# Expert-block pipeline of a fused cross-attention and mixture-of-experts kernel: handshake on the shared PSUM bank of the second matmul, step counts and peeled first trips

A Trainium2 kernel in raw Bass, reviewed for correctness before it was run.

## The reference

~~~python
import numpy as np
import jax
import jax.numpy as jnp
def _softmax(x, axis=-1):
    return jax.nn.softmax(x, axis=axis)
def _gelu(x):
    return jax.nn.gelu(x, approximate=True)
def _silu(x):
    return jax.nn.silu(x)
def _sigmoid(x):
    return jax.nn.sigmoid(x)
def _layernorm(x, axis=-1, eps=1e-05):
    m = jnp.mean(x, axis=axis, keepdims=True)
    v = jnp.var(x, axis=axis, keepdims=True)
    return (x - m) / jnp.sqrt(v + eps)
def _scatter_add(tgt, idx, src, axis=0):
    return tgt.at[idx].add(src)
def _segment_sum(src, seg, n):
    return jax.ops.segment_sum(src, seg, n)
kernel_name = 'mk_xattn_ffn_d1_seqx_r4_9c4b88'
def setup_inputs(seed: int=0):
    np.random.seed(seed)
    _w = jnp.asarray
    def _rec_inputs():
        import jax
        import jax.numpy as jnp
        _rk = jax.random.key(seed)
        x = -0.0002928 + 1 * jax.random.normal(jax.random.fold_in(_rk, 1), (2, 1024, 256), jnp.float32)
        _lenS = 1024 - jax.random.randint(jax.random.fold_in(_rk, 7), (2,), 0, max(1, 1024 // 4) + 1, jnp.int32)
        _lenS2 = 77 - jax.random.randint(jax.random.fold_in(_rk, 8), (2,), 0, max(1, 77 // 4) + 1, jnp.int32)
        _ctx_1024P = jax.random.normal(jax.random.fold_in(_rk, 11), (2, 16, 256), jnp.float32)
        _ctx_1024c = jax.random.dirichlet(jax.random.fold_in(_rk, 511), 0.3 * jnp.ones((16,), jnp.float32), (2, 77))
        _ctx_1024t = jnp.einsum('bsk,bkd->bsd', _ctx_1024c, _ctx_1024P)
        _ctx_1024t = _ctx_1024t * jax.lax.rsqrt(jnp.mean(jnp.square(_ctx_1024t)) + 1e-12) * 0.953939
        ctx_1024 = -0.000514642 + 1.00011 * (_ctx_1024t + 0.3 * jax.random.normal(jax.random.fold_in(_rk, 611), (2, 77, 256), jnp.float32))
        return (x, ctx_1024)
    x, ctx_1024 = _rec_inputs()
    def _L0_xattn_setup():
        import jax, jax.numpy as jnp
        import numpy as np
        EPS = 1e-06
        ROPE_THETA = 10000.0
        def _layernorm(x, w, b):
            mu = jnp.mean(x, axis=-1, keepdims=True)
            var = jnp.var(x, axis=-1, keepdims=True)
            return (x - mu) * jax.lax.rsqrt(var + EPS) * w + b
        def _apply_rope(q):
            b, h, s, d = q.shape
            inv_freq = 1.0 / ROPE_THETA ** (jnp.arange(0, d, 2, dtype=jnp.float32) / d)
            ang = jnp.arange(s, dtype=jnp.float32)[:, None] * inv_freq[None, :]
            cos = jnp.cos(ang)[None, None]
            sin = jnp.sin(ang)[None, None]
            qp = q.reshape(b, h, s, d // 2, 2)
            qe, qo = (qp[..., 0], qp[..., 1])
            out = jnp.stack([qe * cos - qo * sin, qe * sin + qo * cos], axis=-1)
            return out.reshape(b, h, s, d)
        key = jax.random.key(seed)
        ks = jax.random.split(key, 8)
        b, s1, s2, qdim, kdim, H = (2, 512, 256, 256, 256, 16)
        hd = qdim // H
        sc = 0.02
        return {'x': jax.random.normal(ks[0], (b, s1, qdim), jnp.float32), 'y': jax.random.normal(ks[1], (b, s2, kdim), jnp.float32), 'q_w': jax.random.normal(ks[2], (qdim, qdim), jnp.float32) * sc, 'q_b': jnp.zeros((qdim,), jnp.float32), 'kv_w': jax.random.normal(ks[3], (2 * qdim, kdim), jnp.float32) * sc, 'kv_b': jnp.zeros((2 * qdim,), jnp.float32), 'qn_w': jnp.ones((hd,), jnp.float32), 'qn_b': jnp.zeros((hd,), jnp.float32), 'kn_w': jnp.ones((hd,), jnp.float32), 'kn_b': jnp.zeros((hd,), jnp.float32), 'out_w': jax.random.normal(ks[4], (qdim, qdim), jnp.float32) * sc, 'out_b': jnp.zeros((qdim,), jnp.float32)}
    _L0_xattn_all = _L0_xattn_setup()
    _L0_xattn_in = {k: v for k, v in _L0_xattn_all.items() if k in ('q_w', 'q_b', 'kv_w', 'kv_b', 'qn_w', 'qn_b', 'kn_w', 'kn_b', 'out_w', 'out_b')}
    del _L0_xattn_all
    def _L0_ffn_setup():
        import jax, jax.numpy as jnp
        import numpy as np
        TOP_K = 2
        key = jax.random.key(seed)
        ks = jax.random.split(key, 6)
        B, S, D, F, E = (2, 512, 256, 1024, 8)
        sd = 1.0 / np.sqrt(D)
        sf = 1.0 / np.sqrt(F)
        return {'x': jax.random.normal(ks[0], (B, S, D), jnp.float32), 'gate_w': jax.random.normal(ks[1], (D, E), jnp.float32) * sd, 'w1': jax.random.normal(ks[2], (E, D, F), jnp.float32) * sd, 'b1': jax.random.normal(ks[3], (E, F), jnp.float32) * 0.01, 'w2': jax.random.normal(ks[4], (E, F, D), jnp.float32) * sf, 'b2': jax.random.normal(ks[5], (E, D), jnp.float32) * 0.01}
    _L0_ffn_all = _L0_ffn_setup()
    _L0_ffn_in = {k: v for k, v in _L0_ffn_all.items() if k in ('gate_w', 'w1', 'b1', 'w2', 'b2')}
    del _L0_ffn_all
    return {'x': x, 'ctx_1024': ctx_1024, 'L0_xattn_q_w': _L0_xattn_in['q_w'], 'L0_xattn_q_b': _L0_xattn_in['q_b'], 'L0_xattn_kv_w': _L0_xattn_in['kv_w'], 'L0_xattn_kv_b': _L0_xattn_in['kv_b'], 'L0_xattn_qn_w': _L0_xattn_in['qn_w'], 'L0_xattn_qn_b': _L0_xattn_in['qn_b'], 'L0_xattn_kn_w': _L0_xattn_in['kn_w'], 'L0_xattn_kn_b': _L0_xattn_in['kn_b'], 'L0_xattn_out_w': _L0_xattn_in['out_w'], 'L0_xattn_out_b': _L0_xattn_in['out_b'], 'L0_ffn_gate_w': _L0_ffn_in['gate_w'], 'L0_ffn_w1': _L0_ffn_in['w1'], 'L0_ffn_b1': _L0_ffn_in['b1'], 'L0_ffn_w2': _L0_ffn_in['w2'], 'L0_ffn_b2': _L0_ffn_in['b2']}
def reference(x, ctx_1024, L0_xattn_q_w, L0_xattn_q_b, L0_xattn_kv_w, L0_xattn_kv_b, L0_xattn_qn_w, L0_xattn_qn_b, L0_xattn_kn_w, L0_xattn_kn_b, L0_xattn_out_w, L0_xattn_out_b, L0_ffn_gate_w, L0_ffn_w1, L0_ffn_b1, L0_ffn_w2, L0_ffn_b2):
    import jax
    import jax.numpy as jnp
    def _L0_xattn_ref(x, y, q_w, q_b, kv_w, kv_b, qn_w, qn_b, kn_w, kn_b, out_w, out_b):
        import jax, jax.numpy as jnp
        import numpy as np
        EPS = 1e-06
        ROPE_THETA = 10000.0
        def _layernorm(x, w, b):
            mu = jnp.mean(x, axis=-1, keepdims=True)
            var = jnp.var(x, axis=-1, keepdims=True)
            return (x - mu) * jax.lax.rsqrt(var + EPS) * w + b
        def _apply_rope(q):
            b, h, s, d = q.shape
            inv_freq = 1.0 / ROPE_THETA ** (jnp.arange(0, d, 2, dtype=jnp.float32) / d)
            ang = jnp.arange(s, dtype=jnp.float32)[:, None] * inv_freq[None, :]
            cos = jnp.cos(ang)[None, None]
            sin = jnp.sin(ang)[None, None]
            qp = q.reshape(b, h, s, d // 2, 2)
            qe, qo = (qp[..., 0], qp[..., 1])
            out = jnp.stack([qe * cos - qo * sin, qe * sin + qo * cos], axis=-1)
            return out.reshape(b, h, s, d)
        b, s1, c = x.shape
        _, s2, _ = y.shape
        H = 16
        hd = c // H
        scale = hd ** (-0.5)
        q = (x @ q_w.T + q_b).reshape(b, s1, H, hd).transpose(0, 2, 1, 3)
        kv = (y @ kv_w.T + kv_b).reshape(b, s2, 2, H, hd).transpose(2, 0, 3, 1, 4)
        k, v = (kv[0], kv[1])
        q = _layernorm(q, qn_w, qn_b)
        k = _layernorm(k, kn_w, kn_b)
        q = _apply_rope(q) * scale
        attn = jnp.einsum('bhqd,bhkd->bhqk', q, k)
        attn = jax.nn.softmax(attn, axis=-1)
        o = jnp.einsum('bhqk,bhkd->bhqd', attn, v)
        o = o.transpose(0, 2, 1, 3).reshape(b, s1, c)
        return o @ out_w.T + out_b
    def _L0_ffn_ref(x, gate_w, w1, b1, w2, b2):
        import jax, jax.numpy as jnp
        import numpy as np
        TOP_K = 2
        B, S, D = x.shape
        T = B * S
        xf = x.reshape(T, D)
        gate_scores = jax.nn.softmax(xf @ gate_w, axis=-1)
        topk_scores, topk_idx = jax.lax.top_k(gate_scores, TOP_K)
        topk_scores = topk_scores / jnp.sum(topk_scores, axis=-1, keepdims=True)
        h = jax.nn.gelu(jnp.einsum('td,edf->etf', xf, w1) + b1[:, None, :], approximate=False)
        y = jnp.einsum('etf,efd->etd', h, w2) + b2[:, None, :]
        tok = jnp.arange(T)
        y_sel = y[topk_idx.T, tok[None, :]]
        out = jnp.einsum('kt,ktd->td', topk_scores.T, y_sel)
        return out.reshape(B, S, D)
    x = x + _L0_xattn_ref(_layernorm(x, axis=-1), ctx_1024, L0_xattn_q_w, L0_xattn_q_b, L0_xattn_kv_w, L0_xattn_kv_b, L0_xattn_qn_w, L0_xattn_qn_b, L0_xattn_kn_w, L0_xattn_kn_b, L0_xattn_out_w, L0_xattn_out_b)
    x = x + _L0_ffn_ref(_layernorm(x, axis=-1), L0_ffn_gate_w, L0_ffn_w1, L0_ffn_b1, L0_ffn_w2, L0_ffn_b2)
    return x
_drawn_inputs = setup_inputs
def setup_inputs(seed=0):
    import zlib
    import numpy as np
    out = dict(_drawn_inputs(seed))
    spreads = {'L0_xattn_q_b': (0.0, 0.318),
     'L0_xattn_kv_b': (0.0, 0.1),
     'L0_xattn_qn_w': (1.0, 0.6),
     'L0_xattn_qn_b': (0.0, 0.548),
     'L0_xattn_kn_w': (1.0, 0.6),
     'L0_xattn_kn_b': (0.0, 0.8),
     'L0_xattn_out_b': (0.0, 0.1)}
    factors = {'L0_ffn_b1': 8.0, 'L0_ffn_b2': 8.0}
    for name, (base, spread) in spreads.items():
        noise = np.random.default_rng([zlib.crc32(name.encode()), seed]).standard_normal(out[name].shape)
        drawn = base * np.exp(spread * noise) if base else spread * noise
        out[name] = jnp.asarray(drawn.astype(out[name].dtype))
    for name, factor in factors.items():
        out[name] = (out[name] * factor).astype(out[name].dtype)
    return out
~~~

## The kernel before

This version failed with a data race:

~~~text
PsumBankConflict: PSUM bank conflict (core 0): PE WRITE(bank2) and the earlier DVE READ(bank2) both use PSUM bank 2, partitions 0-31, and nothing orders them: the earlier instruction is DVE instruction #703 and engine PE is only synchronized with DVE instructions through #702. Two engines may not access one 2048-byte PSUM bank within the same 32-partition quadrant at the same time, reads included and whether or not their bytes overlap (here partitions 0-127 on DVE and 0-127 on PE): the bank is one single-ported RAM per partition and the hardware does not arbitrate. On trn2 the NEFF runs to completion and NRT reports TRAINIUM_NC_ERROR_TYPE_PSUM_COLLISION (NRT_EXEC_COMPLETED_WITH_ERR, code 1004), a colliding read can return corrupted data and a colliding Activation or DVE write is mostly dropped; measured for every pairing of a PE write, an Activation read or write and a DVE read or write in one block, clean across quadrants and across banks. Order the two with a semaphore wait, or put them on different banks. (neuron-cc's scheduler fences such pairs, in a pass concourse does not run; Tile serializes the accesses to each PSUM bank.)
Prior Instruction I-4110 : DVE TensorTensor out=[dt.float32@probs_set+3328:[[4096, 128], [1, 256]]] in=[dt.float32@bank2_set:[[512, 128], [1, 256]], dt.float32@probs_set:R[DVE_tmp_4115][[4096, 128], [1, 256]]] op=AluOpType.add  update:S[block_steps]++1
[cut]
~~~

Parts that the change does not touch are left out, as marked.

~~~python
from contextlib import ExitStack
import concourse.bass as bass
from concourse import mybir
F32 = mybir.dt.float32
BF16 = mybir.dt.bfloat16
I32 = mybir.dt.int32
ALU = mybir.AluOpType
ACT = mybir.ActivationFunctionType
AX = mybir.AxisListType
P = 128
BATCH, SEQ, D = 2, 1024, 256
KEYS = 77
HEADS, HD = 16, 16
EXPERTS, FF = 8, 1024
TOKENS = BATCH * SEQ
TILES = TOKENS // P
PAIRS = TILES // 2
PAIRS_B = PAIRS // BATCH
KD = D // P
KF = FF // P
HPC = HEADS // KD
BLOCKS = 2 * TOKENS // P + EXPERTS - 1
SLOTS = (EXPERTS - 1) * TOKENS + BLOCKS * P
ROWS = TOKENS + P
LN_EPS, HEAD_EPS = 1e-5, 1e-6
FRONT_STEPS = 27
NORM_STEPS = 4
OUTPUT_STEPS = 2
TAIL_STEPS = 4
ROUTE_STEPS = 18
BLOCK_STEPS = 3
W1_RING = 3
class Steps:
    def __init__(self, eng, sem, base=0):
        self.eng, self.sem, self.base, self.n = eng, sem, base, 0
    def __call__(self, ins):
        ins.then_inc(self.sem, 1)
        self.n += 1
    def sync(self):
        self.eng.wait_ge(self.sem, self.base + self.n)
def xattn_moe_kernel(nc, x, ctx_in, wqT, q_b, wkvT, kv_b, qn_w, qn_b, kn_w, kn_b, woT, out_b,
                     gate_w, w1, b1, w2, b2, c_ident, c_identb, c_upper, c_cos, c_sin, c_sel,
                     c_slots, c_tokens, c_expert, c_block, out):
    x_v = x.rearrange("b (t p) d -> p (b t) d", p=P)
    out_rows = out.rearrange("b s d -> (b s) d")
    slot_table = nc.dram_tensor("slot_table", (SLOTS, 2), I32).ap()
    xn2_rows = nc.dram_tensor("xn2_rows", (ROWS, D), F32).ap()
    acc_rows = nc.dram_tensor("acc_rows", (ROWS, D), F32).ap()
    with ExitStack() as ctx:
        def sb(name, shape, dt=F32):
            return ctx.enter_context(nc.sbuf_tensor(name, shape, dt))
        def sem(name):
            return ctx.enter_context(nc.semaphore(name))
        banks = [ctx.enter_context(nc.psum_tensor(f"bank{n}", [P, 512], F32)) for n in range(8)]
        front_bank, tail_bank = banks[0], banks[1]
        max_banks, score_banks, pv_banks = banks[2:4], banks[4:6], banks[6:8]
        max_ring = max_banks + score_banks
        hT_banks, y_bank, xg_bank = banks[6:8], banks[2], banks[0]
        ident, identb = sb("ident", [P, P]), sb("identb", [P, P], BF16)
        upper = sb("upper", [P, 2, P], BF16)
        sel = sb("sel", [2 * HEADS, HEADS, KEYS], BF16)
        cosw, sinw, ropeb = (sb(n, [P, TILES, HD]) for n in ("cosw", "sinw", "ropeb"))
        hw = sb("hw", [P, 4, HD])
        hws = sb("hws", [P, 2, HD])
        tokens = sb("tokens", [P, TILES], I32)
        expert = sb("expert", [P, 2 + 2 * EXPERTS, EXPERTS])
        blockid = sb("blockid", [1, BLOCKS])
        wq, wo = sb("wq", [P, KD, D]), sb("wo", [P, KD, D])
        bq, bo = sb("bq", [P, D]), sb("bo", [P, D])
        gw = sb("gw", [P, KD, EXPERTS])
        w1b = sb("w1b", [P, W1_RING, KD, FF])
        w2s = sb("w2s", [P, EXPERTS * KF, D])
        b1s = sb("b1s", [P, EXPERTS * KF])
        wsum = sb("wsum", [P, 2 * KD * HEADS + 2 * HEADS])
# ... lines 75 to 95 left out
        qTs = sb("qTs", [P, KD, 2 * P])
        mx = sb("mx", [P, 2, HEADS])
        m2 = sb("m2", [P, 2, 2, HEADS], BF16)
        mTs = sb("mTs", [2 * HEADS, 2 * P], BF16)
        rden = sb("rden", [P, 2, HEADS])
        on = sb("on", [P, 2, D])
        oTs = sb("oTs", [P, 2, KD, P])
        xn2 = sb("xn2", [P, 2, D])
        xn2Ts = sb("xn2Ts", [P, 2, KD, P])
        lsub, pg = sb("lsub", [P, 2, EXPERTS]), sb("pg", [P, 2, EXPERTS])
        ahead_of = sb("ahead_of", [P, 2, EXPERTS, 2 * EXPERTS])[:]
        rank = sb("rank", [P, 2, EXPERTS])
        gs = sb("gs", [P, 4, 2])
        top = sb("top", [P, 2, 2])
        onehot = sb("onehot", [P, 2, 2, EXPERTS])
        mask = sb("mask", [P, 2, EXPERTS], BF16)
        cum = sb("cum", [P, 3, EXPERTS], BF16)
        pos = sb("pos", [P, 2, EXPERTS])
        posk = sb("posk", [P, 2, 2, EXPERTS])
        slots = sb("slots", [P, 2, 2], I32)
        entry = sb("entry", [P, 2, 2, 2], I32)
        nblk, nblki = sb("nblk", [1, 2, EXPERTS]), sb("nblki", [1, 2, EXPERTS], I32)
        ge, gep = (buf[0:1, :, :].rearrange("p a n -> p (a n)")[:, 0:BLOCKS * (EXPERTS - 1)]
                   .rearrange("p (b e) -> p b e", b=BLOCKS) for buf in (qc, qs))
        metaf = (xn[0:1, :, :].rearrange("p a n -> p (a n)")[:, 0:3 * BLOCKS]
                 .rearrange("p (a n) -> p a n", a=3))
        meta = qTs[0:1, 1, 0:2 * BLOCKS].bitcast(I32).rearrange("p (a n) -> p a n", a=2)
        table = qTs[:, 0, 0:2 * BLOCKS].bitcast(I32).rearrange("p (n c) -> p n c", c=2)
        gidx, sidx = sb("gidx", [P, 1], I32), sb("sidx", [P, 1], I32)
        b2s = probs[:, 0:8, :]
        hTs = probs[:, 8:12, :].rearrange("p a (b n) -> p (a b) n", n=P)
        xg, yb, ys = probs[:, 12, :], probs[:, 13, :], probs[:, 14, :]
        xgTs = probs[:, 15, :].rearrange("p (k n) -> p k n", n=P)
        hbT = xall[:, 4:8, :].rearrange("p t (a n) -> p (t a) n", n=P)
        names = """const_in rope_in wq_in wkv_in wo_in ctx_in0 ctx_in1 x_first x_rest b1_in w2_in b2_in
            paced power_ready kvar_ready krs_ready xvar_ready xrs_ready
            x1var_ready x1rs_ready prep cT_done cTs_ready kv_done kc_ready ksq_done kz_ready kzT_done kzT_ready
            ctx_ready front_steps output_steps tail_steps route_steps xn_ready xT_done xnTs_ready q_done qc_ready qsq_done
            qr_ready qT_done qTs_ready  s_done max_done m2_ready mT_done mTs_ready
            st_done exp_done pv_done o_ready oT_done oTs_ready a_done x1_ready xn2_ready xn2_stored
            acc_stored xn2T_done xn2Ts_ready logits_done lsub_ready gexp_done mask_ready rank_done
            slots_ready padded scattered entries_written cum_ready count_done meta_steps meta_ready
            table_in idx_ready gathered xgT_done xgTs_ready hT_done hbT_ready
            gelu_done y_done block_steps y_ready sidx_ready added out_stored""".split()
        s = {n: sem(n) for n in names}
        w1_in = [sem(f"w1_in{n}") for n in range(W1_RING)]
        def settled(eng):
            eng.sem_inc(s["paced"], 1)
        def steps(eng, step):
            step(-1, 0, front=True, ahead=True)
            step(0, 0, front=True, back=True, ahead=True)
            step(1, 0, front=True, back=True, tail=True, ahead=True)
            with eng.Fori(2, PAIRS_B) as i:
                step(i, 0, front=True, back=True, tail=True, route=True, ahead=True)
            with eng.Fori(PAIRS_B, PAIRS - 2) as i:
                step(i, 1, front=True, back=True, tail=True, route=True, ahead=True)
            step(PAIRS - 2, 1, front=True, back=True, tail=True, route=True)
            step(PAIRS - 1, 1, back=True, tail=True, route=True)
            step(PAIRS, 1, tail=True, route=True)
            step(PAIRS + 1, 1, route=True)
        w1_v = w1.rearrange("e (k p) f -> p (e k) f", p=P)
        block = ctx.enter_context(nc.Block())
        @block.sync
        def _(sp):
            sp.dma_start(cin, ctx_in[0]).then_inc(s["ctx_in0"], 16)
            sp.dma_start(wkv, wkvT.rearrange("(k p) n -> p k n", p=P)).then_inc(s["wkv_in"], 16)
            sp.dma_start(ident[:], c_ident).then_inc(s["const_in"], 16)
            sp.dma_start(bkv, kv_b.partition_broadcast(KEYS)).then_inc(s["const_in"], 16)
            for n, v in enumerate((qn_w, qn_b, kn_w, kn_b)):
                sp.dma_start(hw[:, n, :], v.partition_broadcast(P)).then_inc(s["const_in"], 16)
            sp.dma_start(xall[:, 0:2, :], x_v[:, 0:2, :]).then_inc(s["x_first"], 16)
            sp.dma_start(wq[:], wqT.rearrange("(k p) n -> p k n", p=P)).then_inc(s["wq_in"], 16)
            sp.dma_start(bq[:], q_b.partition_broadcast(P)).then_inc(s["wq_in"], 16)
            sp.dma_start(cosw[:], c_cos.rearrange("(t p) n -> p t n", p=P)).then_inc(s["rope_in"], 16)
            sp.dma_start(sinw[:], c_sin.rearrange("(t p) n -> p t n", p=P)).then_inc(s["rope_in"], 16)
            sp.dma_start(identb[:], c_identb).then_inc(s["wo_in"], 16)
            sp.dma_start(sel[:], c_sel).then_inc(s["wo_in"], 16)
            sp.dma_start(xall[:, 2:TILES, :], x_v[:, 2:TILES, :]).then_inc(s["x_rest"], 16)
            sp.dma_start(wo[:], woT.rearrange("(k p) n -> p k n", p=P)).then_inc(s["wo_in"], 16)
            sp.dma_start(bo[:], out_b.partition_broadcast(P)).then_inc(s["wo_in"], 16)
            sp.dma_start(gw[:], gate_w.rearrange("(k p) n -> p k n", p=P)).then_inc(s["wo_in"], 16)
            sp.dma_start(upper[:], c_upper).then_inc(s["wo_in"], 16)
            sp.dma_start(tokens[:], c_tokens).then_inc(s["wo_in"], 16)
            sp.dma_start(expert[:], c_expert).then_inc(s["wo_in"], 16)
            sp.dma_start(blockid[:], c_block).then_inc(s["wo_in"], 16)
            sp.dma_start(slot_table, c_slots).then_inc(s["padded"], 16)
            sp.wait_ge(s["prep"], 1)
# ... lines 183 to 188 left out
            def step(i, b, front=False, back=False, tail=False, route=False, ahead=False):
                t = i - 1
                if tail:
                    sp.wait_ge(s["x1_ready"], 2 * t + 2)
                    sp.dma_start(
                        acc_rows[0:TOKENS, :].rearrange("(t p) d -> p t d", p=P)[:, bass.ds(2 * t, 2), :],
                        xall[:, bass.ds(2 * t, 2), :]).then_inc(s["acc_stored"], 16)
                    sp.wait_ge(s["xn2_ready"], 2 * t + 2)
                    sp.dma_start(
                        xn2_rows[0:TOKENS, :].rearrange("(t p) d -> p t d", p=P)[:, bass.ds(2 * t, 2), :],
                        xn2[:]).then_inc(s["xn2_stored"], 16)
            steps(sp, step)
            sp.wait_ge(s["pv_done"], 8 * PAIRS)
            sp.dma_start(b2s, b2.partition_broadcast(P)).then_inc(s["b2_in"], 16)
            def w1_load(n, place):
                e = sp.value_load(meta[0:1, 0, bass.ds(n, 1)], min_val=0, max_val=EXPERTS - 1)
                sp.dma_start(w1b[:, place, :, :], w1_v[:, bass.ds(KD * e, KD), :]).then_inc(w1_in[place], 16)
            def table_load(n):
                start = sp.value_load(meta[0:1, 1, bass.ds(n, 1)], min_val=0, max_val=SLOTS - P)
                sp.dma_start(table[:, bass.ds(n, 1), :],
                             slot_table[bass.ds(start, P), :].rearrange("p (a c) -> p a c", a=1)
                             ).then_inc(s["table_in"], 16)
                sp.wait_ge(s["table_in"], 16 * n + 16)
# ... lines 212 to 215 left out
            table_load(0)
            for n in range(1, W1_RING):
                w1_load(n, n)
            for n in range(1, W1_RING):
                table_load(n)
            with sp.Fori(0, BLOCKS // W1_RING - 1) as m:
                for place in range(W1_RING):
                    n = W1_RING * m + place
                    table_load(n + W1_RING)
                    sp.wait_ge(s["hT_done"], 2 * n + 2)
                    settled(sp)
                    w1_load(n + W1_RING, place)
            sp.wait_ge(s["added"], 16 * BLOCKS)
            sp.dma_start(out_rows.rearrange("(a r) d -> a (r d)", a=P),
                         acc_rows[0:TOKENS, :].rearrange("(a r) d -> a (r d)", a=P)
                         ).then_inc(s["out_stored"], 16)
            sp.wait_ge(s["out_stored"], 16)
        @block.gpsimd
        def _(pool):
# ... lines 235 to 238 left out
            def step(i, tail=False, route=False, ahead=False):
# ... lines 240 to 244 left out
                if route:
                    pool.wait_ge(s["slots_ready"], r + 1)
                    settled(pool)
                    for j in range(2):
                        for k in range(2):
                            nc.gpsimd.indirect_dma_start(
                                slot_table, bass.IndirectOffsetOnAxis(ap=slots[:, j, k:k + 1], axis=0),
                                entry[:, j, k, :], None).then_inc(s["scattered"], 16)
                    pool.wait_ge(s["scattered"], 64 * r + 64)
# ... lines 254 to 263 left out
            step(1, tail=True, ahead=True)
            with pool.Fori(2, PAIRS - 2) as i:
                step(i, tail=True, route=True, ahead=True)
            step(PAIRS - 2, tail=True, route=True)
# ... lines 268 to 270 left out
            def gather(n):
                pool.wait_ge(s["table_in"], 16 * n + 16)
                settled(pool)
                nc.gpsimd.tensor_copy(gidx[:], table[:, bass.ds(n, 1), 0]).then_inc(s["idx_ready"], 1)
                pool.wait_ge(s["idx_ready"], n + 1)
                settled(pool)
                nc.gpsimd.indirect_dma_start(
                    xg, None, xn2_rows, bass.IndirectOffsetOnAxis(ap=gidx[:, 0:1], axis=0)
                ).then_inc(s["gathered"], 16)
            def add_back(n):
                settled(pool)
                nc.gpsimd.indirect_dma_start(
                    acc_rows, bass.IndirectOffsetOnAxis(ap=sidx[:, 0:1], axis=0), ys, None,
                    compute_op=ALU.add).then_inc(s["added"], 16)
            pool.wait_ge(s["xn2_stored"], 16 + 16 * PAIRS)
            pool.wait_ge(s["acc_stored"], 16 + 16 * PAIRS)
            gather(0)
            for n in range(1, 3):
                pool.wait_ge(s["xgT_done"], n)
                gather(n)
            with pool.Fori(0, BLOCKS - 3) as n:
                pool.wait_ge(s["xgT_done"], n + 3)
                gather(n + 3)
                pool.wait_ge(s["y_ready"], n + 1)
                add_back(n)
            for n in range(BLOCKS - 3, BLOCKS):
                pool.wait_ge(s["y_ready"], n + 1)
                add_back(n)
        @block.scalar
        def _(act):
# ... lines 301 to 359 left out
            def gelu(n):
                for a in range(2):
                    act.wait_ge(s["hbT_ready"], 2 * n + a + 1)
                    nc.scalar.activation(hTs[:, 4 * a:4 * a + 4, :], hbT[:, 4 * a:4 * a + 4, :],
                                         ACT.Gelu).then_inc(s["gelu_done"], 1)
            gelu(0)
            with act.Fori(1, BLOCKS) as n:
                act.wait_ge(s["y_done"], n)
                gelu(n)
        @block.tensor
        def _(pe):
# ... lines 371 to 402 left out
            def scores(i, b, g):
                if g == 0:
                    pe.wait_ge(s["mTs_ready"], i + 1)
                if not (isinstance(i, int) and i == 0 and g < 2):
                    pe.wait_ge(s["exp_done"], 8 * i + g - 1)
                for a in range(2):
# ... lines 409 to 413 left out
            def values(i, b, g):
                pe.wait_ge(s["exp_done"], 8 * i + g + 1)
                if g == 0 and not (isinstance(i, int) and i == 0):
                    pe.wait_ge(s["o_ready"], 2 * i)
                for j in range(2):
# ... lines 419 to 423 left out
            def maxima(f, j):
# ... lines 425 to 428 left out
                for c in range(KD):
                    for g in range(2):
                        if not (isinstance(f, int) and f == 0 and j == 0 and n < 4):
                            pe.wait_ge(s["max_done"], 8 * f + 4 * j + n - 3)
                        mm(max_ring[n][:, 0:4 * KEYS], qTs[:, c, j * P:(j + 1) * P],
# ... lines 434 to 437 left out
            def kz_of(f):
                return kzT[front_batch[0]]
            def transposes(bank, src, split):
                for j in range(2):
                    for k in range(KD):
                        at = (2 * j + k if split else 2 * k + j) * P
                        last = nc.tensor.transpose(bank[:, at:at + P], src[:, j, k * P:(k + 1) * P], ident[:])
                return last
# ... lines 446 to 451 left out
            def step(i, b, front=False, back=False, tail=False, route=False, ahead=False):
# ... lines 453 to 463 left out
                if tail:
                    pe.wait_ge(s["o_ready"], 2 * t + 2)
                    if not (isinstance(t, int) and t == 0):
                        pe.wait_ge(s["x1_ready"], 2 * t)
                    transposes(tail_bank, on, True).then_inc(s["oT_done"], 1)
# ... lines 469 to 517 left out
                if front:
                    pe.wait_ge(s["m2_ready"], f + 1)
                    for j in range(2):
                        last = nc.tensor.transpose(
                            front_bank[0:2 * HEADS, j * P // 2:(j + 1) * P // 2].bitcast(BF16),
                            m2[:, j, :, :].rearrange("p a h -> p (a h)"), identb[:])
                    last.then_inc(s["mT_done"], 1)
                if back:
                    values(i, b, 7)
            step(-1, 0, front=True)
            step(0, 0, front=True, back=True)
            step(1, 0, front=True, back=True, tail=True)
            step(2, 0, front=True, back=True, tail=True, route=True)
            front_batch[0] = 1
            step(3, 0, front=True, back=True, tail=True, route=True)
            with pe.Fori(PAIRS_B, PAIRS - 1) as i:
                step(i, 1, front=True, back=True, tail=True, route=True)
            step(PAIRS - 1, 1, back=True, tail=True, route=True)
            step(PAIRS, 1, tail=True, route=True)
            step(PAIRS + 1, 1, route=True)
            pe.wait_ge(s["cum_ready"], 1)
            mm(tail_bank[:, 128:128 + EXPERTS], upper[:, 1, :], cum[:, 2, :], start=True, stop=True
               ).then_inc(s["count_done"], 1)
            def xg_turn(n):
                pe.wait_ge(s["gathered"], 16 * n + 16)
                for k in range(KD):
                    last = nc.tensor.transpose(xg_bank[:, k * P:(k + 1) * P], xg[:, k * P:(k + 1) * P], ident[:])
                last.then_inc(s["xgT_done"], 1)
            def expert_of(n):
                return pe.value_load(meta[0:1, 0, bass.ds(n, 1)], min_val=0, max_val=EXPERTS - 1)
            def up(n, m, place):
                pe.wait_ge(w1_in[place], 16 * m + 16)
                pe.wait_ge(s["xgTs_ready"], n + 1)
                for j in range(KF):
                    if j % 4 == 0 and not (isinstance(n, int) and n == 0):
                        pe.wait_ge(s["hbT_ready"], 2 * n + j // 4 - 1)
                    for k in range(KD):
                        last = mm(hT_banks[j // 4][:, (j % 4) * P:(j % 4 + 1) * P],
                                  w1b[:, place, k, j * P:(j + 1) * P], xgTs[:, k, :],
                                  start=k == 0, stop=k == KD - 1)
                    if j % 4 == 3:
                        last.then_inc(s["hT_done"], 1)
            def down(n, e):
                for j in range(KF):
                    if j % 4 == 0:
                        pe.wait_ge(s["gelu_done"], 2 * n + j // 4 + 1)
                    last = mm(y_bank[:, 0:D], hTs[:, j, :],
                              w2s[:, bass.ds(KF * e + j, 1), :].rearrange("p a d -> p (a d)"),
                              start=j == 0, stop=j == KF - 1)
                last.then_inc(s["y_done"], 1)
            pe.wait_ge(s["meta_ready"], 1)
            pe.wait_ge(s["w2_in"], 16 * EXPERTS)
            xg_turn(0)
            up(0, 0, 0)
            pe.wait_ge(s["xgTs_ready"], 1)
            xg_turn(1)
            with pe.Fori(0, BLOCKS // W1_RING - 1) as m:
                for j in range(W1_RING):
                    n = W1_RING * m + j
                    e = expert_of(n)
                    up(n + 1, m + (j + 1) // W1_RING, (j + 1) % W1_RING)
                    xg_turn(n + 2)
                    down(n, e)
            for n in range(BLOCKS - W1_RING, BLOCKS):
                e = expert_of(n)
                if n + 1 < BLOCKS:
                    up(n + 1, (n + 1) // W1_RING, (n + 1) % W1_RING)
                if n + 2 < BLOCKS:
                    xg_turn(n + 2)
                down(n, e)
        @block.vector
        def _(dve):
            v = nc.vector
            prep = Steps(dve, s["meta_steps"])
            def centre(w, sums):
                w3 = w.rearrange("p (h d) -> p h d", d=HD)
                prep(v.tensor_reduce(sums, w3, AX.X, ALU.add))
                prep.sync()
                return v.scalar_tensor_tensor(
                    out=w3, in0=sums.unsqueeze(2).to_broadcast(w3.shape), scalar=-1.0 / HD,
                    in1=w3, op0=ALU.mult, op1=ALU.add)
            v.memset(on[:, 0, :], 0.0).then_inc(s["prep"], 1)
            prep(v.memset(kz, 0.0))
            for b in range(BATCH):
                prep(v.memset(vaug[b][:], 1.0))
            prep(v.memset(cum[:], 0.0))
            dve.wait_ge(s["wkv_in"], 16)
            dve.wait_ge(s["const_in"], 96)
            prep(centre(wkv[:, 0, 0:D], wsum[:, 0:16]))
            prep(centre(bkv[:, 0:D], wsum[0:KEYS, 16:32]))
            centre(wkv[:, 1, 0:D], wsum[:, 32:48]).then_inc(s["prep"], 1)
            prep.sync()
            dve.wait_ge(s["prep"], 2)
            def context(b):
                dve.wait_ge(s["kv_done"], b + 1)
                if b:
                    dve.wait_ge(s["kzT_done"], 3)
                v.tensor_tensor(kc, tail_bank[0:KEYS, 0:D], bkv[:, 0:D], ALU.add).then_inc(s["kc_ready"], 1)
                prep(v.tensor_tensor(vaug[b][:, :, 0:HD],
                                     tail_bank[0:KEYS, D:2 * D].rearrange("p (h d) -> p h d", d=HD),
                                     bkv[:, D:2 * D].rearrange("p (h d) -> p h d", d=HD), ALU.add))
                dve.wait_ge(s["ksq_done"], b + 1)
                prep(v.tensor_reduce(krs, ksq.rearrange("p (h d) -> p h d", d=HD), AX.X, ALU.add))
                prep.sync()
                v.tensor_scalar(krs, krs, 1.0 / HD, HEAD_EPS, ALU.mult, ALU.add).then_inc(s["kvar_ready"], 1)
                dve.wait_ge(s["krs_ready"], b + 1)
                k3 = kc.rearrange("p (h d) -> p h d", d=HD)
# ... lines 625 to 678 left out
            def query(f, c, routing):
# ... lines 680 to 683 left out
                for j in range(2):
                    q2 = qc[:, j, :].rearrange("p (h n two) -> p h n two", two=2, n=HD // 2)
                    o2 = qr[:, j, :].rearrange("p (h n two) -> p h n two", two=2, n=HD // 2)
                    sw = sinw[:, bass.ds(2 * f + j, 1), :].rearrange("p a (n two) -> p a n two", two=2)
                    for two in range(2):
                        c(v.tensor_tensor(o2[:, :, :, two], q2[:, :, :, 1 - two],
# ... lines 690 to 694 left out
                for j in range(2):
                    q3 = qc[:, j, :].rearrange("p (h d) -> p h d", d=HD)
                    c(v.tensor_tensor(q3, q3, cosw[:, bass.ds(2 * f + j, 1), :].to_broadcast([P, HEADS, HD]),
                                      ALU.mult))
                routing(0)
# ... lines 700 to 721 left out
                for j in range(2):
                    q3 = qr[:, j, :].rearrange("p (h d) -> p h d", d=HD)
                    v.tensor_tensor(q3, q3, ropeb[:, bass.ds(2 * f + j, 1), :].to_broadcast([P, HEADS, HD]),
                                    ALU.add).then_inc(s["qr_ready"], 1)
            def maxima(f, j):
# ... lines 727 to 747 left out
            def residual(t, c):
                dve.wait_ge(s["a_done"], t + 1)
                for j in range(2):
                    xj = xall[:, bass.ds(2 * t + j, 1), :].rearrange("p a d -> p (a d)")
                    v.tensor_tensor(xj, xj, tail_bank[:, j * D:(j + 1) * D], ALU.add).then_inc(s["x1_ready"], 1)
                dve.wait_ge(s["x1_ready"], 2 * t + 2)
                dve.wait_ge(s["xn2_stored"], 16 * t + 16)
                settled(dve)
                normalise(c, t, lambda j: xall[:, bass.ds(2 * t + j, 1), :].rearrange("p a d -> p (a d)"),
                          xn2, bst2, "x1", "xn2_ready")
            def logits_of():
# ... lines 759 to 810 left out
            def slot_entries(t, c):
# ... lines 812 to 820 left out
                c(v.tensor_copy(entry[:, :, :, 0],
                                tokens[:, bass.ds(2 * t, 2)].unsqueeze(2).to_broadcast([P, 2, 2])))
                c.sync()
                c(v.tensor_tensor(posk[:], onehot[:], pos[:].unsqueeze(2).to_broadcast([P, 2, 2, EXPERTS]), ALU.mult))
                c.sync()
                with nc.allow_low_precision(reason="a sum of one whole number and zeros"):
                    v.tensor_reduce(slots[:], posk[:], AX.X, ALU.add).then_inc(s["slots_ready"], 1)
            def step(i, b, front=False, back=False, tail=False, route=False, ahead=False):
# ... lines 829 to 845 left out
                if front:
                    xs = xall[:, bass.ds(2 * f, 2), :]
                    cf(v.tensor_tensor(xs, xs, bo[:].unsqueeze(1).to_broadcast([P, 2, D]), ALU.add))
                    maxima(f, 0)
# ... lines 850 to 859 left out
            def norm_front(c, f, meanwhile=None):
                normalise(c, f, lambda j: xall[:, bass.ds(2 * f + j, 1), :].rearrange("p a d -> p (a d)"),
                          xn, bst, "x", "xn_ready", meanwhile)
            dve.wait_ge(s["x_first"], 16)
# ... lines 864 to 872 left out
            m = Steps(dve, s["meta_steps"], prep_steps)
            m(v.tensor_scalar(nblki[:, 0, :], tail_bank[0:1, 128:128 + EXPERTS], float(P - 1), None, ALU.add))
            m.sync()
            m(v.tensor_scalar(nblki[:, 1, :], nblki[:, 0, :], P.bit_length() - 1, None, ALU.arith_shift_right))
            m.sync()
            m(v.tensor_copy(nblk[:, 0, :], nblki[:, 1, :]))
            m(v.memset(metaf[:, 2, :], 1.0))
            m.sync()
            m(v.tensor_tensor_scan(nblk[:, 1, :], metaf[:, 2, 0:EXPERTS], nblk[:, 0, :], 0.0, ALU.mult, ALU.add))
            m.sync()
            wide = [1, BLOCKS, EXPERTS - 1]
            ends = nblk[:, 1:2, 0:EXPERTS - 1].to_broadcast(wide)
            m(v.tensor_tensor(ge, blockid[:].unsqueeze(2).to_broadcast(wide), ends, ALU.is_ge))
            m.sync()
            m(v.tensor_tensor(gep, ge, ends, ALU.mult))
            m(v.tensor_reduce(metaf[:, 0, :], ge, AX.X, ALU.add))
            m.sync()
            m(v.tensor_reduce(metaf[:, 1, :], gep, AX.X, ALU.max))
            m(v.tensor_copy(meta[:, 0, :], metaf[:, 0, :]))
            m.sync()
            m(v.tensor_tensor(metaf[:, 2, :], blockid[:], metaf[:, 1, :], ALU.subtract))
            m.sync()
            m(v.tensor_scalar(metaf[:, 1, :], metaf[:, 0, :], float(TOKENS // P), None, ALU.mult))
            m.sync()
            m(v.tensor_tensor(metaf[:, 2, :], metaf[:, 2, :], metaf[:, 1, :], ALU.add))
            m.sync()
            v.tensor_scalar(meta[:, 1, :], metaf[:, 2, :], float(P), None, ALU.mult).then_inc(s["meta_ready"], 1)
            def turned(n):
                dve.wait_ge(s["xgT_done"], n + 1)
                v.tensor_copy(xgTs.rearrange("p k n -> p (k n)"), xg_bank[:, 0:D]).then_inc(s["xgTs_ready"], 1)
            def expert_of(n):
                return dve.value_load(meta[0:1, 0, bass.ds(n, 1)], min_val=0, max_val=EXPERTS - 1)
            def bias(n, e):
                for a in range(2):
                    dve.wait_ge(s["hT_done"], 2 * n + a + 1)
                    if not (isinstance(n, int) and n == 0):
                        dve.wait_ge(s["gelu_done"], 2 * n + a - 1)
                    v.tensor_tensor(hbT[:, 4 * a:4 * a + 4, :], hT_banks[a][:].rearrange("p (j n) -> p j n", n=P),
                                    b1s[:, bass.ds(KF * e + 4 * a, 4)].unsqueeze(2).to_broadcast([P, 4, P]),
                                    ALU.add).then_inc(s["hbT_ready"], 1)
            def result(n, e):
                c = Steps(dve, s["block_steps"], BLOCK_STEPS * n)
                dve.wait_ge(s["y_done"], n + 1)
                c(v.tensor_tensor(yb, y_bank[:, 0:D], b2s[:, bass.ds(e, 1), :].rearrange("p a d -> p (a d)"),
                                  ALU.add))
                dve.wait_ge(s["added"], 16 * n)
                c(v.tensor_copy(sidx[:], table[:, bass.ds(n, 1), 0]))
                c.sync()
                c(v.tensor_scalar(ys, yb, table.bitcast(F32)[:, bass.ds(n, 1), 1], None, ALU.mult))
                c.sync()
                v.memset(gs[:, 3, :], 0.0).then_inc(s["y_ready"], 1)
                dve.wait_ge(s["y_ready"], n + 1)
                assert c.n == BLOCK_STEPS
            dve.wait_ge(s["meta_ready"], 1)
            dve.wait_ge(s["b1_in"], 16)
            dve.wait_ge(s["b2_in"], 16)
            dve.wait_ge(s["acc_stored"], 16 + 16 * PAIRS)
            turned(0)
            bias(0, expert_of(0))
            turned(1)
            with dve.Fori(0, BLOCKS - 2) as n:
                bias(n + 1, expert_of(n + 1))
                turned(n + 2)
                result(n, expert_of(n))
            bias(BLOCKS - 1, expert_of(BLOCKS - 1))
            for n in range(BLOCKS - 2, BLOCKS):
                result(n, expert_of(n))
def kernel(x, ctx_1024, L0_xattn_q_w, L0_xattn_q_b, L0_xattn_kv_w, L0_xattn_kv_b, L0_xattn_qn_w,
           L0_xattn_qn_b, L0_xattn_kn_w, L0_xattn_kn_b, L0_xattn_out_w, L0_xattn_out_b,
           L0_ffn_gate_w, L0_ffn_w1, L0_ffn_b1, L0_ffn_w2, L0_ffn_b2):
    import numpy as np
    import ml_dtypes
    import concourse.bacc as bacc
    from concourse.bass_utils import run_bass_kernel_spmd
    bf16 = ml_dtypes.bfloat16
    place, half = np.arange(SEQ, dtype=np.float32), np.arange(0, HD, 2, dtype=np.float32)
    angle = place[:, None] * (np.float32(1.0) / np.float32(10000.0) ** (half / np.float32(HD)))[None, :]
    scale = np.float32(HD ** -0.5)
    cos = np.repeat(np.cos(angle) * scale, 2, axis=1)
    sin = np.repeat(np.sin(angle) * scale, 2, axis=1)
    sin[:, 0::2] *= -1
    sel = np.zeros((2 * HEADS, HEADS, KEYS), bf16)
    for h in range(HEADS):
        sel[h, h, :] = sel[HEADS + h, h, :] = -1
    before = np.zeros((P, 2, P), bf16)
    before[:, 0, :] = np.triu(np.ones((P, P)), 1)
    before[:, 1, :] = 1
    slots = np.zeros((SLOTS, 2), np.int32)
    slots[:, 0] = TOKENS + np.arange(SLOTS) % P
    ids = np.arange(EXPERTS, dtype=np.float32)
    order = np.concatenate([ids[None, :] < ids[:, None], ids[None, :] > ids[:, None]], axis=1)
    expert = np.concatenate([np.stack([ids, ids * TOKENS]),
                             order.astype(np.float32).reshape(2 * EXPERTS, EXPERTS)])
    expert = np.broadcast_to(expert, (P,) + expert.shape)
    arrays = [x, ctx_1024, np.transpose(L0_xattn_q_w), L0_xattn_q_b, np.transpose(L0_xattn_kv_w),
              L0_xattn_kv_b, L0_xattn_qn_w, L0_xattn_qn_b, L0_xattn_kn_w, L0_xattn_kn_b,
              np.transpose(L0_xattn_out_w), L0_xattn_out_b, L0_ffn_gate_w, L0_ffn_w1, L0_ffn_b1,
              L0_ffn_w2, L0_ffn_b2,
              np.eye(P, dtype=np.float32), np.eye(P).astype(bf16), before,
              np.tile(cos, (BATCH, 1)).astype(np.float32), np.tile(sin, (BATCH, 1)).astype(np.float32),
              sel, slots, np.arange(TOKENS, dtype=np.int32).reshape(TILES, P).T, expert,
              np.arange(BLOCKS, dtype=np.float32).reshape(1, BLOCKS)]
    nc = bacc.Bacc("TRN2", target_bir_lowering=False, num_devices=1)
    given, args = {}, []
    for n, a in enumerate(arrays):
        a = np.ascontiguousarray(a)
        given[f"in_{n}"] = a
        args.append(nc.dram_tensor(f"in_{n}", a.shape, mybir.dt.from_np(a.dtype), kind="ExternalInput").ap())
    args.append(nc.dram_tensor("out_0", (BATCH, SEQ, D), F32, kind="ExternalOutput").ap())
# ... lines 982 to 985 left out
~~~

## The change

The second expert matmul of each block accumulates in one PSUM bank, and the Vector engine drains that bank into `yb` with the bias added. A new semaphore `yb_ready` is raised by the drain, and the tensor engine waits for the previous block's drain before it starts the next accumulation. The same semaphore replaces the internal step that ordered `yb` before the gate scaling, so `BLOCK_STEPS` falls to 2. The first trips on the tensor and Vector engines are written out so that block 0 needs no wait for a block before it.

~~~diff
--- before.py
+++ after.py
@@ -27,9 +27,9 @@
 NORM_STEPS = 4
 OUTPUT_STEPS = 2
 TAIL_STEPS = 4
 ROUTE_STEPS = 18
-BLOCK_STEPS = 3
+BLOCK_STEPS = 2
 W1_RING = 3
 class Steps:
     def __init__(self, eng, sem, base=0):
         self.eng, self.sem, self.base, self.n = eng, sem, base, 0
@@ -135,9 +135,9 @@
             st_done exp_done pv_done o_ready oT_done oTs_ready a_done x1_ready xn2_ready xn2_stored
             acc_stored xn2T_done xn2Ts_ready logits_done lsub_ready gexp_done mask_ready rank_done
             slots_ready padded scattered entries_written cum_ready count_done meta_steps meta_ready
             table_in idx_ready gathered xgT_done xgTs_ready hT_done hbT_ready
-            gelu_done y_done block_steps y_ready sidx_ready added out_stored""".split()
+            gelu_done y_done yb_ready block_steps y_ready sidx_ready added out_stored""".split()
         s = {n: sem(n) for n in names}
         w1_in = [sem(f"w1_in{n}") for n in range(W1_RING)]
         def settled(eng):
             eng.sem_inc(s["paced"], 1)
@@ -557,8 +557,10 @@
                                   start=k == 0, stop=k == KD - 1)
                     if j % 4 == 3:
                         last.then_inc(s["hT_done"], 1)
             def down(n, e):
+                if not (isinstance(n, int) and n == 0):
+                    pe.wait_ge(s["yb_ready"], n)
                 for j in range(KF):
                     if j % 4 == 0:
                         pe.wait_ge(s["gelu_done"], 2 * n + j // 4 + 1)
                     last = mm(y_bank[:, 0:D], hTs[:, j, :],
@@ -570,15 +572,18 @@
             xg_turn(0)
             up(0, 0, 0)
             pe.wait_ge(s["xgTs_ready"], 1)
             xg_turn(1)
-            with pe.Fori(0, BLOCKS // W1_RING - 1) as m:
+            def blocks(m):
                 for j in range(W1_RING):
                     n = W1_RING * m + j
                     e = expert_of(n)
                     up(n + 1, m + (j + 1) // W1_RING, (j + 1) % W1_RING)
                     xg_turn(n + 2)
                     down(n, e)
+            blocks(0)
+            with pe.Fori(1, BLOCKS // W1_RING - 1) as m:
+                blocks(m)
             for n in range(BLOCKS - W1_RING, BLOCKS):
                 e = expert_of(n)
                 if n + 1 < BLOCKS:
                     up(n + 1, (n + 1) // W1_RING, (n + 1) % W1_RING)
@@ -912,13 +917,14 @@
                                     ALU.add).then_inc(s["hbT_ready"], 1)
             def result(n, e):
                 c = Steps(dve, s["block_steps"], BLOCK_STEPS * n)
                 dve.wait_ge(s["y_done"], n + 1)
-                c(v.tensor_tensor(yb, y_bank[:, 0:D], b2s[:, bass.ds(e, 1), :].rearrange("p a d -> p (a d)"),
-                                  ALU.add))
-                dve.wait_ge(s["added"], 16 * n)
+                v.tensor_tensor(yb, y_bank[:, 0:D], b2s[:, bass.ds(e, 1), :].rearrange("p a d -> p (a d)"),
+                                ALU.add).then_inc(s["yb_ready"], 1)
+                if not (isinstance(n, int) and n == 0):
+                    dve.wait_ge(s["added"], 16 * n)
                 c(v.tensor_copy(sidx[:], table[:, bass.ds(n, 1), 0]))
-                c.sync()
+                dve.wait_ge(s["yb_ready"], n + 1)
                 c(v.tensor_scalar(ys, yb, table.bitcast(F32)[:, bass.ds(n, 1), 1], None, ALU.mult))
                 c.sync()
                 v.memset(gs[:, 3, :], 0.0).then_inc(s["y_ready"], 1)
                 dve.wait_ge(s["y_ready"], n + 1)
@@ -929,9 +935,12 @@
             dve.wait_ge(s["acc_stored"], 16 + 16 * PAIRS)
             turned(0)
             bias(0, expert_of(0))
             turned(1)
-            with dve.Fori(0, BLOCKS - 2) as n:
+            bias(1, expert_of(1))
+            turned(2)
+            result(0, expert_of(0))
+            with dve.Fori(1, BLOCKS - 2) as n:
                 bias(n + 1, expert_of(n + 1))
                 turned(n + 2)
                 result(n, expert_of(n))
             bias(BLOCKS - 1, expert_of(BLOCKS - 1))
~~~

## The check

The check is the build for the chip, then a run in the instruction-level simulator with its race detector on. The run must end, and the outputs must be finite and agree with the reference within bounds. The ways it can end:

A. it passes
B. a data race: two accesses to the same memory (SBUF, PSUM or DRAM) that nothing orders, a PSUM bank conflict among them
C. a semaphore race: a wait that different increments can meet, or an increment or clear that is not ordered with a wait and can change what the wait sees
D. deadlock or hang: instructions wait on each other for ever, whether the build finds the cycle, the simulator stops, or the run times out
E. NaN or inf turns up in an output or on the way
F. wrong values: finite, but they differ from the reference by more than the check allows
G. a read of memory that was never written or still holds another tile's data, or an access out of bounds
H. the build refuses the kernel: no space, an operand or instruction that the hardware rules do not allow, or a check of the builder such as low-precision accumulation
I. the chip stops the program with an error

## The review, before the run

There are 39 blocks (`BLOCKS` = 32 + 7), in 13 groups of `W1_RING` = 3.

**Bank 2 (`y_bank`), the reported conflict.** The tensor engine (PE) writes it in `down(n)`, and DVE reads it in `result(n)` after `y_done >= n + 1`. The missing direction is now `pe.wait_ge(s["yb_ready"], n)`. `yb_ready` rises once per `result`, on the `tensor_tensor` that reads the bank, so n means that `result(n-1)` has read it. Every `down` from 1 to 38 has the wait, because only the integer 0 skips it. This closes the exact pair of the message: DVE #703 is the add of `result(0)`, and #702 is `turned(2)`, which `up(2)` already awaited.

**Deadlock from the new wait.** PE runs `up(n+1)`, `xg_turn(n+2)`, `down(n)`; DVE runs `bias(n+1)`, `turned(n+2)`, `result(n)`.
- `down(n)` needs `result(n-1)`.
- `result(n-1)` needs `down(n-1)`, plus `added >= 16(n-1)`.
- That count needs `add_back(n-2)`, which sits behind `gather(n+1)` on Pool. The gather needs `xgT_done >= n+1`, that is `xg_turn(n)`, issued before `down(n-2)`.

Everything points backwards. At the tail, `result(37)` follows `bias(38)`, whose `up(38)` precedes `down(37)`, so `down(38)` can proceed.

**Peeling.** PE runs `blocks(0)` for blocks 0–2, `Fori(1, 12)` for 3–35, then 36–38. DVE biases 0 and 1 by hand, 2–37 in `Fori(1, 37)`, then 38. `turned` covers 0–2, then 3–38; `result` covers 0, 1–36, then 37 and 38. Each block occurs once. `up(3, 1, 0)` waits for `w1_in[0] >= 32`, the second load of that place.

**`block_steps`.** Two calls remain, `sidx` and `ys`, base 2n; the closing `c.sync()` waits for 2n + 2, the exact total. The assertion holds.

**`yb`, `ys`, `sidx`.**
- `dve.wait_ge(s["yb_ready"], n + 1)` orders the add before the scale. The scale does not read `sidx`, so the dropped step lost no dependency.
- `c.sync()` precedes the memset that raises `y_ready`, so Pool's scatter sees finished `ys` and `sidx`.
- Both are overwritten only after `added >= 16 * n`. Only one accumulating DMA is therefore in flight, and successive adds into `acc_rows` are ordered through DVE.
- The next write of `yb` follows the sync on the scale that read it.

**Other buffers on later trips.**
- `xg_bank`: `xg_turn(n+2)` follows `up(n+1)`, which waited for `xgTs_ready >= n+2`.
- `xgTs`: `turned(n+2)` waits for `xgT_done` n+3, which PE raises after `up(n+1)`.
- `hT_banks`: `up(n)` half a waits for `hbT_ready >= 2n + a - 1`, the bias of the same half one block earlier.
- `hbT`: DVE waits for `gelu_done >= 2n + a - 1`.
- `hTs`: gelu(n) waits for `y_done >= n`.
- `gidx` and `xg`: `gather(n+3)` waits for `xgT_done >= n+3`, which follows the previous gather's completion.
- `w1b`: a reload waits for `hT_done >= 2n + 2`.
- `table`: each block has its own column; DVE's read is ordered through Pool's `table_in` wait, the gather and PE.

**Build and limits.** About 92 semaphores are used of the 256 on the core, of which some are reserved. The largest visible block-phase DMA count is 624. The dynamic forms are unchanged; only constant trips are added.

**Numerics.** Block starts reach at most (112 + 38) · 128 = `SLOTS - P`. Padding slots carry weight 0 and distinct dummy rows. `start=j == 0` begins each accumulation. The operation order is unchanged.

**Least trust.** The old run stopped around block 1, so later reuse of `sidx` and `ys` against the scatter DMA, and the final values, have not been seen in a run. `residual` puts `settled(dve)` after a comparable DMA wait, while `result` does not. DVE's own in-order wait should suffice, as it does for PE on `gathered`. Routing and attention code is partly hidden.

Chances: A 0.73, B 0.09, C 0.03, D 0.03, E 0.01, F 0.07, G 0.01, H 0.02, I 0.01.

Forecast: A.

## The result

The version passed the check.

## Why

**Bank 2, PE write against DVE read.** This is the pair the earlier run failed on. The message names the DVE add that reads `bank2_set` and writes `probs_set+3328`. Since 13 · 256 = 3328, that output is `yb`, so the instruction is the add of `result`. The message also says that PE was synchronized with DVE only through the instruction before it.

The old code shows why. On each trip of DVE's loop, `result(n)` follows `turned(n + 2)`. PE reaches `down(n + 1)` after `up(n + 2)`, which waits for `xgTs_ready` n + 3, raised by `turned(n + 2)`. Nothing on PE waited for the add itself.

The change puts `.then_inc(s["yb_ready"], 1)` on that add and `pe.wait_ge(s["yb_ready"], n)` ahead of the matmuls of `down`. One add per block raises the count, so n means that `result(n-1)` has read the bank. Blocks 1 to 38 all take the wait; only the integer 0 skips it.

Two slips in the number, neither run:
- n - 1 would admit `down(n)` after `result(n-2)` only, and leave the old conflict open.
- n + 1 would hang. On PE the wait stands before the matmuls whose last one raises `y_done`. On DVE `dve.wait_ge(s["y_done"], n + 1)` stands before the add that raises `yb_ready`. PE would wait for DVE's add, and DVE for PE's matmul.

**No cycle from the correct wait.** `down(n)` needs the add of `result(n-1)`, which stands before that block's wait on `added`. The whole of `result(n-1)` is a stricter demand: it needs `down(n-1)`, and `added` from `add_back(n-2)`. Pool issues this after `gather(n+1)` (for n up to 37), which needs `xg_turn(n)`; PE issues that before `down(n-2)`. Each of these points to earlier work.

**Each block once.** PE covers 0–2, 3–35 and 36–38. DVE's `result` covers 0, 1–36, 37 and 38. Had DVE's loop kept `Fori(0, BLOCKS - 2)` after the peel, `result(0)` would be issued twice. `yb_ready` would then run one ahead of the blocks (not run).

**The step counter.** The add no longer counts in `block_steps`, so two steps remain and `BLOCK_STEPS = 2` matches the base 2n. With 3 left in place, `assert c.n == BLOCK_STEPS` would have stopped the build (not run).

**`yb` into the scale.** `dve.wait_ge(s["yb_ready"], n + 1)` replaces the first `c.sync()`. The Trainium skill's page "VectorE: DVE Perf Modes" says that the drain between Vector instructions does not make a same-engine read after write safe, and that AWS's compiler treats one as needing a semaphore, so a wait belongs here. Its stale reads were measured on consecutive instructions and went away with one Vector instruction between; here the `sidx` copy stands between, and the wait does not lean on it.

**`ys` and `sidx` against the scatter.** `dve.wait_ge(s["added"], 16 * n)` holds both writes until `add_back(n-1)` has landed. It also keeps one accumulating DMA in flight at a time.

**What stays open.** Semaphore, peels and step count changed together, so the pass supports the set. It does not show whether the peels were needed. The code left out above was covered by the run, but its ordering cannot be argued from the page.

## On a chip

No chip run is shown. The expert loop orders its bank 2 accesses by semaphores and not by timing, which should carry over. The size of the error from the chip's `Gelu` table is open: the Trainium skill's page "ScalarE: Activation LUTs" describes activations as piecewise cubic approximations, and nothing shown compares the simulator's Gelu with the chip's.

## The review in hindsight

The forecast was right. Three steps decided it. The review checked that `pe.wait_ge(s["yb_ready"], n)` stands before every `down` from 1 to 38. It followed the new wait backwards through `added`, `gather` and `xg_turn` and found no cycle. It then counted the peeled trips on PE and DVE and matched two steps to the assertion.

One claim stands without its argument, the words "DVE #703 is the add of `result(0)`, and #702 is `turned(2)`". With code left out above, the instruction numbers cannot be counted from the page. The message names the add in `result`, and PE's waits reach just to the `turned` before it on every trip of the old DVE loop. Block 0 is still the likely reading: the order is missing from the first trip, so a detector that goes by ordering would report `down(1)` against `result(0)`. "The old run stopped around block 1" rests on the same reading. The conclusion did not depend on it, because the new wait closes the pair for every block.

## What to carry to other kernels

When a PSUM bank is filled again on every loop trip, look for two waits: the reader on the fill, and the next fill on the reader. The earlier run failed with only the first present. When such a wait is added, count its value for the first, a middle and the last trip, and follow the chain across all engines to see that it only points to earlier work. When a step moves to its own semaphore, recount the counter it left and find the wait that now covers the dropped dependency.
